# A change to a kernel

A Trainium2 kernel in raw Bass. Each change is traced through the code before it is run; then its result is given, and at the end why.

## The inputs

The reference program's inputs, by name, type and shape:

~~~text
x: float32 [12500, 256]
src: int32 [212500]
dst: int32 [212500]
L0_gnn_W: float32 [8, 256, 32]
L0_gnn_a_src: float32 [8, 32, 1]
L0_gnn_a_dst: float32 [8, 32, 1]
L0_ffn_Wr: float32 [256, 8]
L0_ffn_br: float32 [8]
L0_ffn_W1: float32 [8, 256, 256]
L0_ffn_b1: float32 [8, 256]
L0_ffn_g1: float32 [8, 256]
L0_ffn_be1: float32 [8, 256]
L0_ffn_m1: float32 [8, 256]
L0_ffn_v1: float32 [8, 256]
L0_ffn_W2: float32 [8, 256, 256]
L0_ffn_b2: float32 [8, 256]
L0_ffn_g2: float32 [8, 256]
L0_ffn_be2: float32 [8, 256]
L0_ffn_m2: float32 [8, 256]
L0_ffn_v2: float32 [8, 256]
L0_ffn_Wo: float32 [8, 256, 256]
L0_ffn_bo: float32 [8, 256]
L1_gnn_weight: float32 [512, 256]
L1_gnn_bias: float32 [256]
L1_ffn_gate_w: float32 [256, 8]
L1_ffn_gate_b: float32 [8]
L1_ffn_w1: float32 [8, 256, 1024]
L1_ffn_b1: float32 [8, 1024]
L1_ffn_w2: float32 [8, 1024, 256]
L1_ffn_b2: float32 [8, 256]
~~~

## The kernel

This version passes the check below. Parts that the changes do not touch are left out, as marked.

~~~python
import math
from contextlib import ExitStack
import concourse.bass as bass
from concourse import mybir
FP32 = mybir.dt.float32
BF16 = mybir.dt.bfloat16
F32R = mybir.dt.float32r
I32 = mybir.dt.int32
U32 = mybir.dt.uint32
ALU = mybir.AluOpType
ACT = mybir.ActivationFunctionType
AX = mybir.AxisListType
ADD, SUB, MUL, MAX, MIN = ALU.add, ALU.subtract, ALU.mult, ALU.max, ALU.min
REDUCE_MAX = bass.bass_isa.ReduceOp.max
P = 128
N = 12500
D = 256
KB = D // P
# ... lines 19 to 21 left out
NX = 8
LN_EPS, BN_EPS, ATT_EPS = 1e-5, 1e-3, 1e-10
LEAK = 0.2
NT = -(-N // P)
# ... lines 26 to 28 left out
NG = NT // GT
assert NG * GT == NT and NG % 2 == 0
ET = -(-E // P)
ETAIL = E - (ET - 1) * P
RB = -(-ET // P)
CH = 6
HT = CH // 2
CE = CH * P
RING = 4
MINC = 2
PADR = -(-(CE * (MINC + RING) + P) // P)
EROWS = RB * P + PADR
NOWHERE = 1 << 14
VT = 128
HUGE = 1e30
NA = D + H
NV = NA + 1
ND = 2 * H + 1
# ... lines 47 to 53 stand in the diff
FILL = -(-NX * SLOTS // (NT // GM * P))
XW = 2 * D + 2
# ... lines 56 to 62 stand in the diff
        def sem(ctx, name, pool_dma=False):
            if pool_dma:
                return top.enter_context(nc.semaphore(name))
            one = ctx.enter_context(nc.semaphore(name))
            of_phase.append(one)
            return one
        of_phase = []
        def phase(program, *args):
            with ExitStack() as ctx:
                program(nc, *args, ctx, sem, sbuf, psum)
                with nc.Block() as block:
                    @block.gpsimd
                    def _(gp):
                        for one in of_phase:
                            gp.sem_clear(one)
                of_phase.clear()
        def sbuf(ctx, name, shape, dt=FP32):
            return ctx.enter_context(nc.sbuf_tensor(name, shape, dt))
        def psum(ctx, name, shape=(P, 512), dt=FP32):
            return ctx.enter_context(nc.psum_tensor(name, list(shape), dt))
        k = {}
        k["void"] = scratch["void"]
        k["void_rows"] = iter(range(VOID))
        k["ident"] = sbuf(top, "ident", [P, P])
# ... lines 87 to 101 left out
def first_turn(eng, k, one, count=1):
    for _ in range(count):
        n = next(k["void_rows"])
        eng.dma_start(k["void"][n:n + 1, :], k["ident"][0:1, 0:16]).then_inc(one, 16)
def prepare(nc, a, k, scratch, ctx, sem, sbuf, psum):
# ... lines 107 to 125 left out
    row = sbuf(ctx, "visit_row", [1, 2 * P])
# ... lines 127 to 131 left out
    ps = psum(ctx, "ps_p")
    def s_(name):
        return sem(ctx, "p_" + name)
    padded, loaded, consts, floats, turned = map(s_, ("padded", "loaded", "consts", "floats", "turned"))
    reduced, written, spread, dve, tiles_ok = map(s_, ("reduced", "written", "spread", "dve", "tiles_ok"))
    listed, span_ok = map(s_, ("listed", "span_ok"))
    fetched = [sem(ctx, f"p_fetched{i}", pool_dma=True) for i in range(2)]
    full = RB * P * P
    with nc.Block() as block:
        @block.gpsimd
        def _(gp):
# ... lines 143 to 148 left out
            gp.memset(k["ident"][:, :], 0.0).then_inc(consts, 1)
# ... lines 150 to 158 left out
            for i in range(2):
                gp.indirect_dma_start(out=edge_i[:, i, :], out_offset=None,
                                      in_=scratch["dst_p"].rearrange("(r c) -> r c", c=P),
                                      in_offset=bass.IndirectOffsetOnAxis(ap=tiles_i[:, i:i + 1], axis=0)).then_inc(fetched[i], 16)
        @block.sync
        def _(sp):
            sp.wait_ge(padded, 4)
            r = ET - 1 - (RB - 1) * P
            for name in ("dst", "src"):
                e = a[name]
                sp.dma_start(raw[name][:, 0:RB - 1, :],
                             e[0:(RB - 1) * P * P].rearrange("(b r c) -> r b c", r=P, c=P)).then_inc(loaded, 16)
                sp.dma_start(raw[name][0:r, RB - 1, :],
                             e[(RB - 1) * P * P:(ET - 1) * P].rearrange("(r c) -> r c", c=P)).then_inc(loaded, 16)
                sp.dma_start(raw[name][r:r + 1, RB - 1, 0:ETAIL],
                             e[(ET - 1) * P:E].rearrange("(r c) -> r c", r=1)).then_inc(loaded, 16)
            sp.wait_ge(loaded, 96)
# ... lines 176 to 184 left out
            for i, to in enumerate((lows, highs)):
                sp.dma_start(to[:, :], ends_d[i:i + 1, :].to_broadcast([P, RB * P])).then_inc(spread, 16)
            sp.wait_ge(listed, 64)
        @block.vector
        def _(v):
            n = [0]
            def step(ins):
                n[0] += 1
                ins.then_inc(dve, 1)
                v.wait_ge(dve, n[0])
            v.wait_ge(loaded, 96)
            nc.vector.tensor_copy(dst_f[:, :, :], raw["dst"][:, :, :]).then_inc(floats, 1)
            v.wait_ge(floats, 1)
            nc.vector.tensor_reduce(ends[:, 0, :], dst_f[:, :, :], AX.X, MIN).then_inc(reduced, 1)
            nc.vector.tensor_reduce(ends[:, 1, :], dst_f[:, :, :], AX.X, MAX).then_inc(reduced, 1)
# ... lines 200 to 240 left out
        def _(pe):
            pe.wait_ge(consts, 8)
            pe.wait_ge(span_ok, 1)
            nc.tensor.transpose(ps[0:1, 0:P], span[:, 0:1], k["ident"][:, :])
            nc.tensor.transpose(ps[0:1, P:2 * P], span[:, 1:2], k["ident"][:, :]).then_inc(turned, 1)
def project_attention(nc, a, k, scratch, ctx, sem, sbuf, psum):
# ... lines 247 to 257 left out
    xT = [sbuf(ctx, f"xT1_{i}", [P, D]) for i in range(2)]
    gmax = [sbuf(ctx, f"gmax{i}", [P, H]) for i in range(2)]
    zb = sbuf(ctx, "shift_z", [P, NT, H])
    ps_t = [psum(ctx, f"ps1_t{i}") for i in range(2)]
    ps_h = [psum(ctx, f"ps1_h{i}") for i in range(2)]
    w_in = sem(ctx, "a_w_in")
# ... lines 264 to 274 left out
    xT_ok = sem(ctx, "a_xT")
    prod = sem(ctx, "a_prod")
    h_ok = sem(ctx, "a_h_ok")
# ... lines 278 to 282 left out
    passed = sem(ctx, "a_passed")
# ... lines 284 to 287 left out
        for par in range(2):
            body(NG - 2 + par, NG // 2 - 1, par, par == 1)
    def rows(dram, g, n=GT):
        return dram[bass.ds(g * (GT * P), n * P), :].rearrange("(t p) f -> p t f", p=P)
    with nc.Block() as block:
        @block.sync
        def _(sp):
# ... lines 295 to 299 left out
            def load(g, i, par, last):
                sp.wait_ge(x_free[par], i * 16 + 16)
                if not last:
                    sp.dma_start(xg[par][:, :, :], rows(a["x"], g)).then_inc(x_in[par], 16)
                else:
                    sp.dma_start(xg[par][:, 0:GT - 1, :], rows(a["x"], g, GT - 1)).then_inc(x_in[par], 16)
                    sp.wait_ge(x_in[par], 16 * (i + 1))
                    sp.dma_start(xg[par][0:TAIL, GT - 1, :], a["x"][(NT - 1) * P:N, :]).then_inc(x_in[par], 16)
            groups(sp, load)
        @block.vector
        def _(v):
# ... lines 311 to 348 left out
        def _(gp):
# ... lines 350 to 361 left out
        def _(pe):
# ... lines 363 to 388 left out
        def _(s):
# ... lines 390 to 415 left out
def hold(eng, passed):
    eng.sem_inc(passed, 1)
class Gather:
    def __init__(self, nc, k, scratch, table, width, tag, ctx, sem, sbuf):
        self.nc, self.k, self.scratch, self.table, self.tag = nc, k, scratch, table, tag
        self.rows = sbuf(ctx, f"{tag}_ring", [P, RING * CH, width])
# ... lines 422 to 425 left out
        self.ready = sem(ctx, f"{tag}_ready")
        self.free = sem(ctx, f"{tag}_free")
        self.passed = sem(ctx, f"{tag}_passed")
    def stage(self, sp):
        k, g_ = self.k, self
        def chunk(g, e0):
            sp.wait_ge(g_.free, g + 1)
            for to, name in ((g_.src, "src_p"), (g_.dst, "dst_p")):
                sp.dma_start(to[:, bass.ds(g % RING, 1), :].rearrange("p x c -> p (x c)"),
                             g_.scratch[name][bass.ds(e0, CE)].rearrange("(p c) -> p c", c=CH)).then_inc(g_.staged, 16)
            sp.wait_ge(g_.staged, g * 32 + 32)
        done = sp.alloc_register(f"{g_.tag}_sp_done")
        edge = sp.alloc_register(f"{g_.tag}_sp_edge")
        sp.reg_mov(done, 0)
        with sp.Fori(0, NT) as n:
            count = sp.value_load(k["visits"][0:1, bass.ds(n + VT, 1)], min_val=MINC, max_val=ET)
# ... lines 442 to 471 left out
def node_tiles(eng, k, name, start, first_chunk, chunk, end):
    done = eng.alloc_register(name)
    eng.reg_mov(done, 0)
    def tile(n, par, half):
        count = eng.value_load(k["visits"][0:1, bass.ds(n + VT, 1)], min_val=MINC, max_val=ET)
        start(n, par)
        first_chunk(0 if half is None else eng.snap(done, min_val=1, max_val=NT * ET), n, par, half)
# ... lines 479 to 487 left out
    end(eng.snap(done, min_val=1, max_val=NT * ET), 1)
def node_numbers(nc, k, v, node_no, nodes_ok, passed):
    for par in range(2):
        nc.vector.tensor_scalar(node_no[par][:, :], k["iota"][:, :], float((par - 2) * P), None, ADD).then_inc(nodes_ok, 1)
    def start(n, par):
        v.wait_ge(nodes_ok, n + 1)
        nc.vector.tensor_scalar(node_no[par][:, :], node_no[par][:, :], float(2 * P), None, ADD).then_inc(nodes_ok, 1)
        v.wait_ge(nodes_ok, n + 3)
        hold(v, passed)
# ... lines 497 to 504 left out
def nothing(*args):
    pass
class Split:
    def __init__(self, sbuf, ctx, name, shape):
        self.high = sbuf(ctx, name + "_high", shape, F32R)
        self.low = sbuf(ctx, name + "_low", shape, F32R)
    def lower(self, nc, full, *index):
        high, low = self.at(*index)
        return nc.vector.tensor_tensor(low, full, high.bitcast(FP32), SUB)
    def at(self, *index):
        index = (slice(None),) + index
        return self.high[index], self.low[index]
def products_of(nc, out, pairs):
    steps = [(x, y, i, j) for i, j in ((0, 1), (1, 0), (0, 0)) for x, y in pairs]
    for n, (x, y, i, j) in enumerate(steps):
        last = nc.tensor.matmul(out, x[i], y[j], start=n == 0, stop=n == len(steps) - 1)
    return last
def attention_edges(nc, k, scratch, ctx, sem, sbuf, psum):
# ... lines 523 to 526 left out
    ident = sbuf(ctx, "ea_ident", [P, P], BF16)
    w = sbuf(ctx, "ea_w", [P, CH, H])
    NR = ND + 1
    rows = sbuf(ctx, "ea_rows", [P, NT, NR])
# ... lines 531 to 540 left out
    ps_t = [psum(ctx, f"ea_t{i}") for i in range(2)]
# ... lines 542 to 544 left out
    nodes_ok, S1_ok, T_ok, ST_ok, S2_ok, E_ok, summed = map(s_, ("nodes", "S1_ok", "T_ok", "ST_ok", "S2_ok", "E_ok", "summed"))
# ... lines 546 to 552 left out
    with nc.Block() as block:
        @block.sync
        def _(sp):
            gat.stage(sp)
        @block.gpsimd
        def _(gp):
            gat.gather(gp)
        @block.vector
        def _(v):
# ... lines 562 to 564 left out
            nc.vector.tensor_copy(ident[:, :], k["ident"][:, :]).then_inc(ones_ok, 1)
# ... lines 566 to 616 left out
            def chunk(g, n, par):
                build(g, n, par)
                weigh(g)
                scores(g)
                release(g)
# ... lines 622 to 626 left out
        def _(pe):
# ... lines 628 to 630 left out
            def turn(g):
                for b in range(2):
                    pe.wait_ge(S1_ok, g * 2 + (b + 1))
                    hold(pe, gat.passed)
                    for j in range(HT):
                        last = nc.tensor.matmul(ps_t[b][:, j * P:(j + 1) * P],
                                                half_of(g, b)[:, j:j + 1, :].rearrange("p x n -> p (x n)"), ident[:, :],
                                                start=True, stop=True)
                    last.then_inc(T_ok, 1)
# ... lines 640 to 666 left out
            def chunk(g, n, par):
                turn(g)
                add_up(g, 0, par)
                hand_out(g, n)
                add_up(g, 1, par)
# ... lines 672 to 677 left out
        def _(s):
# ... lines 679 to 684 left out
            def chunk(g, n, par):
                for b in range(2):
                    s.wait_ge(T_ok, g * 2 + (b + 1))
                    nc.scalar.copy(ST[:, b * HT:(b + 1) * HT, :].rearrange("p t n -> p (t n)"), ps_t[b][:, 0:HT * P])\
                        .then_inc(ST_ok, 1)
                s.wait_ge(dl_ok, g + 1)
                nc.scalar.activation(w[:, :, :], lk[:, :, :], ACT.Exp).then_inc(w_ok, 1)
                for b in range(2):
                    s.wait_ge(summed, g * 2 + (b + 3))
                    hold(s, gat.passed)
                    nc.scalar.copy(S2[:, b * HT:(b + 1) * HT, :], half_of(g, b)).then_inc(S2_ok, 1)
                s.wait_ge(w_ok, g + 1)
                nc.scalar.copy(V[:, :, D:NA], w[:, :, :]).then_inc(wV_ok, 1)
# ... lines 698 to 713 left out
def mean_edges(nc, k, scratch, ctx, sem, sbuf, psum):
# ... lines 715 to 723 left out
    with nc.Block() as block:
        @block.sync
        def _(sp):
            gat.stage(sp)
        @block.gpsimd
        def _(gp):
            gat.gather(gp)
        @block.vector
        def _(v):
            start = node_numbers(nc, k, v, node_no, nodes_ok, gat.passed)
            def chunk(g, n, par):
                v.wait_ge(gat.staged, g * 32 + 32)
                for b in range(2):
                    v.wait_ge(summed, g * 2 + (b + 1))
                    incidence(nc, v, gat, S[:, b * HT:(b + 1) * HT, :], node_no, g, b, par).then_inc(S_ok, 1)
# ... lines 739 to 742 left out
        def _(pe):
# ... lines 744 to 748 left out
            def chunk(g, n, par):
                pe.wait_ge(gat.ready, g + 1)
                for b in range(2):
                    pe.wait_ge(S_ok, g * 2 + (b + 1))
                    for j in range(b * HT, (b + 1) * HT):
                        last = nc.tensor.matmul(ps_acc[par][:, 0:D], S[:, j, :],
                                                gat.slot(g, j).rearrange("p x f -> p (x f)"), start=False, stop=False)
                    last.then_inc(summed, 1)
                pe.wait_ge(summed, g * 2 + 4)
                pe.sem_inc(gat.free, 1)
# ... lines 759 to 785 left out
        self.n, self.half, self.par = n, half, par
    def next(self):
        return Group(self.n + 1, self.half + self.par, 1 - self.par)
    def prev(self):
        return Group(self.n - 1, self.half - 1 + self.par, 1 - self.par)
def mixture(nc, a, k, scratch, ctx, sem, sbuf, psum):
# ... lines 792 to 809 left out
    pair = range(2)
# ... lines 811 to 817 left out
    XT = [Split(sbuf, ctx, f"mXT{i}", [P, KB, T2]) for i in pair]
# ... lines 819 to 839 left out
    w_in, bn_in, bn_T, bn_copied, bn_eps, bn_pow, bn_sub, bn_ok = map(s_, (
# ... lines 841 to 845 left out
    T_ok, XT_ok, lg_ps, lg_ok, lm_ok, ls_in, le_ok, ls_ok, lr_ok, wg_ok = map(s_, (
        "T_ok", "XT_ok", "lg_ps", "lg_ok", "lm_ok", "ls_in", "le_ok", "ls_ok", "lr_ok", "wg_ok"))
    wT_ps, wT_ok, bo_ps, acc_ok = map(s_, ("wT_ps", "wT_ok", "bo_ps", "acc_ok"))
    p1_ok, h1_ok, p2_ok, h2_ok, y_ps, y_ok = map(s_, ("p1_ok", "h1_ok", "p2_ok", "h2_ok", "y_ps", "y_ok"))
    T2_ok, XT2_ok, pr_ps, pr_ok = map(s_, ("T2_ok", "XT2_ok", "pr_ps", "pr_ok"))
    x2_out = [s_(f"x2_out{i}") for i in pair]
    passed, filled, fill_ok = map(s_, ("passed", "filled", "fill_ok"))
    h1_high = s_("h1_high")
    W_stage = [s_(f"W_stage{i}") for i in pair]
    W_high, W_low, XT_low, XT2_low, h1_low, h2_low = map(s_, ("W_high", "W_low", "XT_low", "XT2_low", "h1_low", "h2_low"))
# ... lines 856 to 866 left out
    def stage_part(n):
        W, name, e = stages[n]
        return (slice(e, e + 2),) if name else ()
    def rows(dram, q):
        return dram[bass.ds(q.n * T2, T2), :].rearrange("(t p) f -> p t f", p=P)
    with nc.Block() as block:
        @block.sync
        def _(sp):
# ... lines 875 to 878 left out
            def load(q):
                sp.wait_ge(g_free, q.n + 1)
                sp.dma_start(U[q.par][:, :, :], rows(scratch["agg_a"], q)).then_inc(g_in[q.par], 16)
                sp.dma_start(R[q.par][:, :, :], rows(scratch["resid_a"], q)).then_inc(g_in[q.par], 16)
# ... lines 883 to 916 left out
        def _(gp):
# ... lines 918 to 944 left out
        def _(v):
# ... lines 946 to 970 left out
            def low(x, full, ready, at, done):
# ... lines 972 to 1107 left out
        def _(pe):
            pe.wait_ge(bn_in, 160)
            nc.tensor.transpose(psT[:, 0:5 * NB], bn_rows[0][:, :], k["ident"][0:5 * NB, 0:5 * NB]).then_inc(bn_T, 1)
            nc.tensor.transpose(psR[:, 0:5 * NB], bn_rows[1][:, :], k["ident"][0:5 * NB, 0:5 * NB]).then_inc(bn_T, 1)
# ... lines 1112 to 1114 left out
            def turn(q, x, count, done):
                pe.wait_ge(xl_ok, count * GM)
                for b in range(KB):
                    for j in range(GM):
                        last = nc.tensor.transpose(psT[:, b * T2 + j * P:b * T2 + (j + 1) * P], x[:, j, b * P:(b + 1) * P],
                                                   k["ident"][:, :])
                last.then_inc(done, 1)
# ... lines 1122 to 1131 left out
                    last = nc.tensor.transpose(psR[0:NX, j * P:(j + 1) * P], wg[q.par][:, j, :], k["ident"][:, :])
# ... lines 1133 to 1138 left out
            def layer1(q, e):
                pe.wait_ge(h1_ok, q.n * NX + (e + 1))
                for m in range(KB):
                    last = products_of(nc, ps1[e % 2][:, m * T2:(m + 1) * T2],
                                       [(W1.at(e, b, slice(m * P, (m + 1) * P)), XT[q.par].at(b)) for b in range(KB)])
                last.then_inc(p1_ok, 1)
            def layer2(q, e):
                pe.wait_ge(h1_ok, q.n * NX + (e + 1) + 2)
                pe.wait_ge(h2_ok, q.n * NX + (e + 1))
                pe.wait_ge(h1_low, q.n * NX + (e + 3))
                for m in range(KB):
                    last = products_of(nc, ps2[e % 2][:, m * T2:(m + 1) * T2],
                                       [(W2.at(e, b, slice(m * P, (m + 1) * P)), h1[e % 2].at(b)) for b in range(KB)])
                last.then_inc(p2_ok, 1)
# ... lines 1153 to 1204 left out
        def _(s):
# ... lines 1206 to 1215 left out
            def relu(ps, parts, layer, ready, done, lowered, q, e):
                s.wait_ge(ready, q.n * NX + (e + 1))
                s.wait_ge(lowered, q.n * NX + (e + 1))
                for m in range(KB):
                    c = e * KB + m
                    for part in parts:
                        last = nc.scalar.activation(part[:, m, :], ps[e % 2][:, m * T2:(m + 1) * T2], ACT.Relu,
                                                    bias=bn_b[layer][:, c:c + 1], scale=bn_s[layer][:, c:c + 1])
# ... lines 1224 to 1266 left out
def route(nc, a, k, scratch, out, ctx, sem, sbuf, psum):
    pair = range(2)
    Wg = sbuf(ctx, "rWg", [P, KB, NX])
    gb = sbuf(ctx, "rgb", [P, NX])
    bias = sbuf(ctx, "rbias", [P, D])
# ... lines 1272 to 1279 left out
    tok = [sbuf(ctx, f"tok{i}", [P, GT]) for i in pair]
# ... lines 1281 to 1291 left out
    xT = [sbuf(ctx, f"rxT{i}", [P, D]) for i in pair]
# ... lines 1293 to 1295 left out
    first = sbuf(ctx, "rfirst", [P, GT])
# ... lines 1297 to 1303 left out
    ps_t = [psum(ctx, f"r_ps_t{i}") for i in pair]
# ... lines 1305 to 1308 left out
    w_in, const, rdeg_ok, tok_ok = map(s_, ("w_in", "const", "rdeg_ok", "tok_ok"))
# ... lines 1310 to 1313 left out
    st_ok, mv_ok, ve_ok, rs_ok, xl_ok, T_ok, xT_ok, lg_ps = map(s_, (
        "st_ok", "mv_ok", "ve_ok", "rs_ok", "xl_ok", "T_ok", "xT_ok", "lg_ps"))
    dv, le_in, le_ok, oh_ok, cum_ps, slot_ok, pr_ok = map(s_, ("dv", "le_in", "le_ok", "oh_ok", "cum_ps", "slot_ok", "pr_ok"))
    tot_ps, tot_ok, passed = map(s_, ("tot_ps", "tot_ok", "passed"))
    def groups(eng, body):
        for par in range(2):
# ... lines 1320 to 1323 left out
        for par in range(2):
            body(NG - 2 + par, NG // 2 - 1, par, par == 1)
    def rows(dram, g, n=GT):
        return dram[bass.ds(g * (GT * P), n * P), :].rearrange("(t p) f -> p t f", p=P)
    with nc.Block() as block:
        @block.sync
        def _(sp):
# ... lines 1331 to 1333 left out
            def load(g, i, par, last):
                sp.wait_ge(g_free, g + 1)
                sp.dma_start(AG[par][:, :, :], rows(scratch["agg_b"], g)).then_inc(g_in[par], 16)
                sp.dma_start(TP[par][:, :, :], rows(scratch["top_b"], g)).then_inc(g_in[par], 16)
                sp.dma_start(X2[par][:, :, :], rows(scratch["x2"], g)).then_inc(g_in[par], 16)
            groups(sp, load)
        @block.gpsimd
        def _(gp):
# ... lines 1342 to 1351 left out
            def body(g, i, par, last):
# ... lines 1353 to 1366 left out
                for j in range(GT):
                    gp.indirect_dma_start(out=scratch["buf"], out_offset=bass.IndirectOffsetOnAxis(ap=slot_i[par][:, j:j + 1], axis=0),
                                          in_=XR[par][:, j, :], in_offset=None,
                                          bounds_check=NX * SLOTS - 1, oob_is_err=False).then_inc(sent[par], 16)
            gp.wait_ge(w_in, 48)
# ... lines 1372 to 1375 left out
        def _(v):
# ... lines 1377 to 1379 left out
            nc.vector.tensor_scalar(rdeg[:, :], k["deg"][:, :], 1.0, None, MAX).then_inc(rdeg_ok, 1)
            for par in pair:
                nc.vector.tensor_scalar(tok[par][:, :], tok_i[:, :], float((par - 2) * GT * P), None, ADD).then_inc(tok_ok, 1)
# ... lines 1383 to 1385 left out
            v.wait_ge(w_in, 48)
            v.wait_ge(tok_ok, 4)
            v.sem_inc(oh_ok, 1)
            def body(g, i, par, last):
                v.wait_ge(g_in[par], i * 48 + 48)
                for j in range(GT):
                    nc.vector.scalar_tensor_tensor(AG[par][:, j, :], AG[par][:, j, :], rdeg[:, bass.ds(g * GT + j, 1)],
                                                   TP[par][:, j, :], MUL, ADD).then_inc(o_ok, 1)
# ... lines 1394 to 1398 left out
                for j in range(GT):
                    nc.vector.scalar_tensor_tensor(XR[par][:, j, D:2 * D], AG[par][:, j, :], rn[par][:, j:j + 1],
                                                   X2[par][:, j, :], MUL, ADD).then_inc(x3_ok, 1)
                v.wait_ge(x3_ok, g * GT + GT)
                v.sem_inc(g_free, 1)
# ... lines 1404 to 1409 left out
                nc.vector.tensor_scalar(tok[par][:, :], tok[par][:, :], float(2 * GT * P), None, ADD).then_inc(pr_ok, 1)
                v.wait_ge(rs_ok, g + 1)
                for j in range(GT):
                    nc.vector.tensor_scalar(XR[par][:, j, 0:D], XR[par][:, j, D:2 * D], mv[par][:, j, 0:1],
                                            rs[par][:, j:j + 1], SUB, MUL).then_inc(xl_ok, 1)
# ... lines 1415 to 1420 left out
                def step(ins):
                    n[0] += 1
                    ins.then_inc(dv, 1)
                    v.wait_ge(dv, g * STEPS + n[0])
# ... lines 1425 to 1428 left out
                nc.vector.tensor_tensor(lg[:, :, :], lg[:, :, :], wide(lm[:, :]), SUB).then_inc(le_in, 1)
# ... lines 1430 to 1433 left out
                step(nc.vector.tensor_reduce(lm[:, :], lg[:, :, :], AX.X, MAX))
                step(nc.vector.tensor_tensor(eq[:, :, :], lg[:, :, :], wide(lm[:, :]), ALU.is_equal))
                step(nc.vector.tensor_tensor(eq[:, :, :], eq[:, :, :], less(), MUL))
                step(nc.vector.tensor_reduce(first[:, :], eq[:, :, :], AX.X, MIN))
                step(nc.vector.tensor_tensor(oh[:, :, :], less(), wide(first[:, :]), ALU.is_equal))
# ... lines 1439 to 1443 left out
                nc.vector.tensor_copy(XR[par][:, :, 2 * D + 1], tok[par][:, :]).then_inc(tok_ok, 1)
                v.wait_ge(cum_ps, g + 1)
                step(nc.vector.tensor_tensor(eq[:, :, :], ps_c[:, 0:GT * NX].rearrange("p (t e) -> p t e", t=GT),
                                             oh[:, :, :], MUL))
                nc.vector.tensor_copy(before_[:, 0, :], before_[:, GT, :]).then_inc(oh_ok, 1)
                step(nc.vector.tensor_reduce(pos[:, :], eq[:, :, :], AX.X, ADD))
                step(nc.vector.tensor_scalar(over[:, :], pos[:, :], float(CAP), float(FAR), ALU.is_ge, MUL))
                step(nc.vector.scalar_tensor_tensor(pos[:, :], pos[:, :], float(NX * SLOTS), over[:, :], ADD, ADD))
                v.wait_ge(tok_ok, g + 5)
                nc.vector.scalar_tensor_tensor(slot_i[par][:, :], first[:, :], float(SLOTS), pos[:, :], MUL, ADD)\
# ... lines 1454 to 1456 left out
            nc.vector.tensor_scalar(cf[:, :], ps_l[0:1, 0:NX], float(CAP), 1.0 / TC, MIN, MUL).then_inc(tot_ok, 1)
            v.wait_ge(tot_ok, 1)
            nc.vector.tensor_scalar(cf[:, :], cf[:, :], 0.5 - 0.5 / TC, None, ADD).then_inc(tot_ok, 1)
            v.wait_ge(tot_ok, 2)
            nc.vector.tensor_scalar(k["chunks"][:, :], cf[:, :], 1.0, None, MAX).then_inc(tot_ok, 1)
        @block.tensor
        def _(pe):
            pe.wait_ge(w_in, 48)
            pe.wait_ge(tok_ok, 4)
            def body(g, i, par, last):
                for j in range(GT + 1):
                    if j < GT:
                        pe.wait_ge(xl_ok, g * GT + (j + 1))
                        if j >= 2:
                            pe.wait_ge(xT_ok, g * GT + (j - 1))
                        for b in range(KB):
                            last_i = nc.tensor.transpose(ps_t[j % 2][:, b * P:(b + 1) * P],
                                                         XR[par][:, j, b * P:(b + 1) * P], k["ident"][:, :])
                        last_i.then_inc(T_ok, 1)
                    if j:
                        pe.wait_ge(xT_ok, g * GT + j)
                        for b in range(KB):
                            last_i = nc.tensor.matmul(ps_l[:, (j - 1) * NX:j * NX], xT[(j - 1) % 2][:, b * P:(b + 1) * P],
# ... lines 1480 to 1490 left out
        def _(s):
            s.sem_inc(ss_ok, 1)
            for par in pair:
                first_turn(s, k, x_out[par])
            def body(g, i, par, last):
                for j in range(GT):
                    s.wait_ge(o_ok, g * GT + (j + 1))
                    s.wait_ge(ss_ok, g * GT + (j + 1))
                    nc.scalar.activation(sq[:, :], AG[par][:, j, :], ACT.Square, accum_out=ss[par][:, j:j + 1])\
                        .then_inc(ss_ok, 1)
                s.wait_ge(x3_ok, g * GT + GT)
                if not last:
                    s.dma_start(rows(out, g), XR[par][:, :, D:2 * D]).then_inc(x_out[par], 16)
                else:
                    s.dma_start(rows(out, g, GT - 1), XR[par][:, 0:GT - 1, D:2 * D]).then_inc(x_out[par], 16)
                    s.dma_start(out[(NT - 1) * P:N, :], XR[par][0:TAIL, GT - 1, D:2 * D]).then_inc(x_out[par], 16)
                for j in range(GT):
                    s.wait_ge(T_ok, g * GT + (j + 1))
                    nc.scalar.copy(xT[j % 2][:, :], ps_t[j % 2][:, 0:D]).then_inc(xT_ok, 1)
                s.wait_ge(le_in, g + 1)
                nc.scalar.activation(lg[:, :, :], lg[:, :, :], ACT.Exp).then_inc(le_ok, 1)
            groups(s, body)
            s.wait_ge(x_out[0], 16 * (NG // 2 + 1))
# ... lines 1514 to 1529 stand in the diff
    odd = sbuf(ctx, "xodd", [P, CT, D], I32)
# ... lines 1531 to 1586 stand in the diff
                    gp.indirect_dma_start(out=out, out_offset=bass.IndirectOffsetOnAxis(ap=tok[:, j:j + 1], axis=0),
                                          in_=YR[:, j, :], in_offset=None,
# ... lines 1589 to 1692 stand in the diff
        "L1_gnn_weight", "L1_gnn_bias", "L1_ffn_gate_w", "L1_ffn_gate_b",
        "L1_ffn_w1", "L1_ffn_b1", "L1_ffn_w2", "L1_ffn_b2"]
_SCRATCH = {"tab_a": (NP, NA), "resid_a": (NP, D), "agg_a": (NP, NV), "x2": (NP, D), "top_b": (NP, D),
            "tab_b": (NP, D), "agg_b": (NP, D), "buf": (NT // GM * FILL * P, XW),
            "void": (VOID, 16)}
_INT_SCRATCH = {"src_p": (EROWS * P,), "dst_p": (EROWS * P,)}
def kernel(**inputs):
    import numpy as _np
    import concourse.bacc as _bacc
    from concourse.bass_utils import run_bass_kernel_spmd as _run
    nc = _bacc.Bacc("TRN2", target_bir_lowering=False, num_devices=1)
    arrays, args = {}, {}
    for name in _INS:
        x = _np.ascontiguousarray(inputs[name])
        arrays[f"in_{name}_dram"] = x
        args[name] = nc.dram_tensor(f"in_{name}_dram", x.shape, mybir.dt.from_np(x.dtype), kind="ExternalInput").ap()
    scratch = {n: nc.dram_tensor(n, s, FP32, kind="Internal").ap() for n, s in _SCRATCH.items()}
    scratch.update({n: nc.dram_tensor(n, s, I32, kind="Internal").ap() for n, s in _INT_SCRATCH.items()})
# ... lines 1711 to 1714 left out
~~~

## The check

Each version is built for the chip and then run in the instruction-level simulator with its race detector on. The run must end, and the outputs must be finite and agree with the reference within bounds. A version can fail by a data race, a semaphore race, a deadlock, NaN or inf, wrong values, a read of memory that it has not written, or a refusal by the build. The simulator fills memory that was never written with NaN and refuses most reads of bytes that still belong to an earlier tile. The race detector takes semaphore waits and drains, with what follows from them, as order. Queue order serves between TensorE's matmuls and transposes, except in the row-tile case below; on another engine it does not order a compute instruction's write after an earlier compute instruction's read, whatever the distance. It also counts as data races, when nothing orders them, two engines on one PSUM bank and 32-partition quadrant, reads included; two matmuls from different row tiles of one tiling mode into one bank and quadrant; and two Pool instructions in which different Q7 cores both read or both write the same 16 partitions, the cores being counted from each operand's start partition. A wait on an engine's compute instruction covers its earlier compute instructions. Most reads of SBUF or PSUM bytes last written under another tensor's name are refused, padding included.

## Change 1, to the kernel above

~~~diff
--- before.py
+++ after.py
@@ -47,7 +47,7 @@
 FH = 1024
 FB = FH // P
 CAP = max(1, math.ceil(1.25 * N / NX))
-TC = 512
+TC = 256
 CT = TC // P
 SLOTS = -(-CAP // TC) * TC
 GM = 2
@@ -56,7 +56,7 @@
 FAR = 1 << 16
 BIGGEST = 3.4028234663852886e38
 NN_INF = 1e4
-VOID = 16
+VOID = 24
 def build(nc, a, out, scratch):
     top = ExitStack()
     with top:
@@ -1514,16 +1514,22 @@
             s.wait_ge(x_out[1], 16 * (NG // 2 + 2))
 def experts(nc, a, k, scratch, out, ctx, sem, sbuf, psum):
     pair = range(2)
-    w1 = [sbuf(ctx, f"xw1{i}", [P, KB, FH]) for i in pair]
-    w2 = [sbuf(ctx, f"xw2{i}", [P, FB, D]) for i in pair]
-    b2 = [sbuf(ctx, f"xb2{i}", [P, D]) for i in pair]
+    WF = KB * FH + FB * D
+    PIECES = 8
+    WP = WF // PIECES
+    RH = 4
+    AHEAD = 2
+    stage = [sbuf(ctx, f"xw_stage{i}", [P, WF]) for i in pair]
+    W = [Split(sbuf, ctx, f"xw{i}", [P, WF]) for i in pair]
+    b2 = sbuf(ctx, "xb2", [P, NX, D])
     b1r = sbuf(ctx, "xb1r", [NX * FB, P])
     b1T = sbuf(ctx, "xb1T", [P, NX * FB])
     b1 = [sbuf(ctx, f"xb1{i}", [P, FB]) for i in pair]
     XN = sbuf(ctx, "xXN", [P, CT, D])
-    XB = sbuf(ctx, "xXB", [P, CT, XW - D])
-    xT = sbuf(ctx, "xxT", [P, KB, TC])
-    hid = sbuf(ctx, "xhid", [P, FB, TC])
+    XB = sbuf(ctx, "xXB", [P, 2, CT, XW - D])
+    XT = Split(sbuf, ctx, "xxT", [P, KB, TC])
+    hid = Split(sbuf, ctx, "xhid", [P, RH, TC])
+    hid_full = sbuf(ctx, "xhid_full", [P, RH, TC])
     Y = sbuf(ctx, "xY", [P, CT, D])
     C = sbuf(ctx, "xC", [P, CT, D])
     Z = sbuf(ctx, "xZ", [P, CT, D])
@@ -1531,56 +1537,74 @@
     num = sbuf(ctx, "xnum", [P, CT, D])
     YR = sbuf(ctx, "xYR", [P, CT, D])
     tok = sbuf(ctx, "xtok", [P, CT], I32)
-    ps_t = [psum(ctx, f"x_ps_t{i}") for i in pair]
-    ps_h = [psum(ctx, f"x_ps_h{i}") for i in pair]
-    ps_y = [psum(ctx, f"x_ps_y{i}") for i in pair]
+    ps_t = psum(ctx, "x_ps_t")
+    ps_h = [psum(ctx, f"x_ps_h{i}") for i in range(RH)]
+    ps_y = [psum(ctx, f"x_ps_y{i}") for i in range(CT)]
     def s_(name):
         return sem(ctx, "x_" + name)
-    b_in, b_T, b_ok, bc_ok = map(s_, ("b_in", "b_T", "b_ok", "bc_ok"))
+    b_in, b_T, b_ok, bc_ok, b2_in, blank = map(s_, ("b_in", "b_T", "b_ok", "bc_ok", "b2_in", "blank"))
     w_in = [s_(f"w_in{i}") for i in pair]
-    n_in, n_free, r_in, r_free = map(s_, ("n_in", "n_free", "r_in", "r_free"))
-    T_ok, xT_ok, h_ps, h_ok, y_ps, y_ok = map(s_, ("T_ok", "xT_ok", "h_ps", "h_ok", "y_ps", "y_ok"))
+    W_high, W_low, n_in, r_in, r_free = map(s_, ("W_high", "W_low", "n_in", "r_in", "r_free"))
+    T_ok, xT_high, xT_low = map(s_, ("T_ok", "xT_high", "xT_low"))
+    h_ps, h_ok, h_low, l2_ok, y_ps, y_ok = map(s_, ("h_ps", "h_ok", "h_low", "l2_ok", "y_ps", "y_ok"))
     dv, row_ok, row_free, passed = map(s_, ("dv", "row_ok", "row_free", "passed"))
     sent = sem(ctx, "x_sent", pool_dma=True)
     STEPS = 8
+    MOST = NX * SLOTS // TC + 1
+    def w1_at(par, part, b, m):
+        return W[par].at()[part][:, b * FH + m * P:b * FH + (m + 1) * P]
+    def w2_at(par, part, m):
+        return W[par].at()[part][:, KB * FH + m * D:KB * FH + (m + 1) * D]
+    def piece(x, n):
+        return x[:, n * WP:(n + 1) * WP]
     def all_experts(eng, name, before, chunk, after):
         done = eng.alloc_register(name)
         eng.reg_mov(done, 0)
         row = eng.alloc_register(name + "_row")
-        def one(e, i, par, last):
+        def here():
+            return eng.snap(done, min_val=0, max_val=MOST), eng.snap(row, min_val=0, max_val=(MOST - 2) * TC)
+        def step():
+            eng.reg_add(done, done, 1)
+            eng.reg_add(row, row, TC)
+        def one(e, i, par, left):
             count = eng.value_load(k["chunks"][0:1, bass.ds(e, 1)], min_val=1, max_val=SLOTS // TC)
-            g = eng.snap(done, min_val=0, max_val=NX * SLOTS // TC)
-            before(e, i, par, g)
             eng.reg_mov(row, e * SLOTS)
-            with eng.Fori(0, count):
-                g = eng.snap(done, min_val=0, max_val=NX * SLOTS // TC)
-                chunk(g, eng.snap(row, min_val=0, max_val=(NX * SLOTS // TC - 1) * TC), par)
-                eng.reg_add(done, done, 1)
-                eng.reg_add(row, row, TC)
-            if not last:
-                after(e, i, par, eng.snap(done, min_val=0, max_val=NX * SLOTS // TC))
-        with eng.Fori(0, NX // 2 - 1) as i:
+            before(e, i, par, eng.snap(done, min_val=0, max_val=MOST))
+            chunk(*here(), e, par, left > 0)
+            step()
+            with eng.Fori(1, count):
+                chunk(*here(), e, par, False)
+                step()
+            after(e, i, par, left)
+        with eng.Fori(0, NX // 2 - 2) as i:
             for par in range(2):
-                one(i * 2 + par, i, par, False)
-        for par in range(2):
-            one(NX - 2 + par, NX // 2 - 1, par, True)
+                one(i * 2 + par, i, par, 9)
+        for n in range(4):
+            one(NX - 4 + n, NX // 2 - 2 + n // 2, n % 2, 3 - n)
         return done
     def nothing(*args):
         pass
     with nc.Block() as block:
         @block.sync
         def _(sp):
-            def chunk(g, row, par):
-                rows = scratch["buf"][bass.ds(row, TC), :].rearrange("(t p) f -> p t f", p=P)
-                sp.wait_ge(n_free, g + 1)
-                sp.dma_start(XN[:, :, :], rows[:, :, 0:D]).then_inc(n_in, 16)
+            sp.dma_start(b1r[:, :], a["L1_ffn_b1"].rearrange("e (m p) -> (e m) p", p=P)).then_inc(b_in, 16)
+            sp.dma_start(b2[:, :, :], a["L1_ffn_b2"].rearrange("(x e) d -> x e d", x=1).to_broadcast([P, NX, D])).then_inc(b2_in, 16)
+            first_turn(sp, k, r_in)
+            def rows(row):
+                return scratch["buf"][bass.ds(row, TC), :].rearrange("(t p) f -> p t f", p=P)
+            def chunk(g, row, e, par, first):
+                sp.wait_ge(T_ok, g + 1)
+                sp.dma_start(XN[:, :, :], rows(row)[:, :, 0:D]).then_inc(n_in, 16)
                 sp.wait_ge(r_free, g + 1)
-                sp.dma_start(XB[:, :, :], rows[:, :, D:XW]).then_inc(r_in, 16)
-            all_experts(sp, "x_sp", nothing, chunk, nothing)
+                sp.dma_start(XB[:, bass.ds(g % 2, 1), :, :].rearrange("p x t f -> p (x t) f"), rows(row)[:, :, D:XW]).then_inc(r_in, 16)
+            done = all_experts(sp, "x_sp", nothing, chunk, nothing)
+            g = sp.snap(done, min_val=1, max_val=MOST)
+            sp.wait_ge(T_ok, g + 1)
+            sp.dma_start(XN[:, :, :], rows(0)[:, :, 0:D]).then_inc(n_in, 16)
         @block.gpsimd
         def _(gp):
             gp.sem_inc(row_free, 1)
-            def chunk(g, row, par):
+            def chunk(g, row, e, par, first):
                 gp.wait_ge(row_ok, g + 1)
                 hold(gp, passed)
                 for j in range(CT):
@@ -1589,104 +1613,180 @@
                                           bounds_check=N - 1, oob_is_err=False).then_inc(sent, 16)
                 gp.wait_ge(sent, g * (16 * CT) + 16 * CT)
                 gp.sem_inc(row_free, 1)
-            all_experts(gp, "x_pool", nothing, chunk, nothing)
+            done = all_experts(gp, "x_pool", nothing, chunk, nothing)
+            chunk(gp.snap(done, min_val=1, max_val=MOST), None, None, None, False)
         @block.vector
         def _(v):
+            v.sem_inc(y_ok, 1)
+            nc.vector.memset(Y[:, :, :], 0.0).then_inc(blank, 1)
+            nc.vector.memset(XB[:, 1, :, :], float(FAR)).then_inc(blank, 1)
+            v.wait_ge(b_T, 1)
+            nc.vector.tensor_copy(b1T[:, :], ps_t[:, 0:NX * FB]).then_inc(b_ok, 1)
+            v.wait_ge(blank, 2)
             v.sem_inc(r_free, 1)
-            v.sem_inc(y_ok, 2)
-            v.wait_ge(b_T, 1)
-            nc.vector.tensor_copy(b1T[:, :], ps_t[0][:, 0:NX * FB]).then_inc(b_ok, 1)
-            def before(e, i, par, g):
-                v.wait_ge(w_in[par], i * 48 + 48)
-                hold(v, passed)
-            def chunk(g, row, par):
+            def lower(par, n, ready):
+                v.wait_ge(W_high, ready)
+                high, low = W[par].at()
+                nc.vector.tensor_tensor(piece(low, n), piece(stage[par], n), piece(high, n).bitcast(FP32), SUB).then_inc(W_low, 1)
+            def turned_low(at):
+                v.wait_ge(xT_high, at)
+                nc.vector.tensor_tensor(XT.low[:, :, :], ps_t[:, :].rearrange("p (b t) -> p b t", b=KB),
+                                        XT.high[:, :, :].bitcast(FP32), SUB).then_inc(xT_low, 1)
+            def finish(g):
                 n = [0]
                 def step(ins):
                     n[0] += 1
                     ins.then_inc(dv, 1)
                     v.wait_ge(dv, g * STEPS + n[0])
+                def xb(lo, hi):
+                    return XB[:, bass.ds((g + 1) % 2, 1), :, lo:hi].rearrange("p x t f -> p (x t) f")
                 v.wait_ge(r_in, g * 16 + 16)
-                for j in range(CT):
-                    v.wait_ge(y_ps, g * CT + (j + 1))
-                    nc.vector.tensor_tensor(Y[:, j, :], ps_y[j % 2][:, 0:D], b2[par][:, :], ADD).then_inc(y_ok, 1)
-                v.wait_ge(y_ok, g * CT + CT + 2)
-                step(nc.vector.tensor_tensor(Y[:, :, :], Y[:, :, :], XB[:, :, D:D + 1].to_broadcast([P, CT, D]), MUL))
-                step(nc.vector.tensor_scalar(C[:, :, :], Y[:, :, :], -BIGGEST, BIGGEST, MAX, MIN))
-                step(nc.vector.tensor_tensor(odd[:, :, :], C[:, :, :], Y[:, :, :], ALU.not_equal))
-                step(nc.vector.tensor_tensor(num[:, :, :], Y[:, :, :], Y[:, :, :], ALU.is_equal))
-                step(nc.vector.tensor_scalar(Z[:, :, :], C[:, :, :], -NN_INF, NN_INF, MAX, MIN))
-                step(nc.vector.tensor_tensor(Z[:, :, :], Z[:, :, :], num[:, :, :], MUL))
+                yield step(nc.vector.tensor_tensor(Y[:, :, :], Y[:, :, :], xb(D, D + 1).to_broadcast([P, CT, D]), MUL))
+                yield step(nc.vector.tensor_scalar(C[:, :, :], Y[:, :, :], -BIGGEST, BIGGEST, MAX, MIN))
+                yield step(nc.vector.tensor_tensor(odd[:, :, :], C[:, :, :], Y[:, :, :], ALU.not_equal))
+                yield step(nc.vector.tensor_tensor(num[:, :, :], Y[:, :, :], Y[:, :, :], ALU.is_equal))
+                yield step(nc.vector.tensor_scalar(Z[:, :, :], C[:, :, :], -NN_INF, NN_INF, MAX, MIN))
+                yield step(nc.vector.tensor_tensor(Z[:, :, :], Z[:, :, :], num[:, :, :], MUL))
                 hold(v, passed)
-                step(nc.vector.copy_predicated(C[:, :, :], odd[:, :, :], Z[:, :, :]))
+                yield step(nc.vector.copy_predicated(C[:, :, :], odd[:, :, :], Z[:, :, :]))
                 v.wait_ge(row_free, g + 1)
-                step(nc.vector.tensor_copy(tok[:, :], XB[:, :, D + 1]))
-                nc.vector.tensor_tensor(YR[:, :, :], C[:, :, :], XB[:, :, 0:D], ADD).then_inc(row_ok, 1)
+                step(nc.vector.tensor_copy(tok[:, :], xb(D + 1, D + 2).rearrange("p t f -> p (t f)")))
+                nc.vector.tensor_tensor(YR[:, :, :], C[:, :, :], xb(0, D), ADD).then_inc(row_ok, 1)
                 v.wait_ge(row_ok, g + 1)
                 v.sem_inc(r_free, 1)
-            all_experts(v, "x_dve", before, chunk, nothing)
+                yield
+            for n in range(PIECES):
+                lower(0, n, n + 1)
+            turned_low(1)
+            v.wait_ge(b2_in, 16)
+            def chunk(g, row, e, par, first):
+                last = finish(g)
+                for m in range(FB):
+                    v.wait_ge(h_ok, g * FB + (m + 1))
+                    hold(v, passed)
+                    nc.vector.tensor_tensor(hid.low[:, m % RH, :], hid_full[:, m % RH, :],
+                                            hid.high[:, m % RH, :].bitcast(FP32), SUB).then_inc(h_low, 1)
+                    if first:
+                        lower(1 - par, m, (e + 1) * PIECES + (m + 1))
+                    next(last)
+                turned_low(g + 2)
+                v.wait_ge(y_ps, g + 2)
+                hold(v, passed)
+                for j in range(CT):
+                    ins = nc.vector.tensor_tensor(Y[:, j, :], ps_y[j][:, 0:D], b2[:, bass.ds(e, 1), :].rearrange("p x d -> p (x d)"), ADD)
+                ins.then_inc(y_ok, 1)
+                v.wait_ge(y_ok, g + 2)
+            done = all_experts(v, "x_dve", nothing, chunk, nothing)
+            for _ in finish(v.snap(done, min_val=1, max_val=MOST)):
+                pass
         @block.tensor
         def _(pe):
-            pe.sem_inc(n_free, 1)
+            pe.sem_inc(T_ok, 1)
+            pe.sem_inc(y_ps, 1)
+            pe.sem_inc(l2_ok, RH)
             pe.wait_ge(b_in, 16)
-            nc.tensor.transpose(ps_t[0][:, 0:NX * FB], b1r[:, :], k["ident"][0:NX * FB, 0:NX * FB]).then_inc(b_T, 1)
+            nc.tensor.transpose(ps_t[:, 0:NX * FB], b1r[:, :], k["ident"][0:NX * FB, 0:NX * FB]).then_inc(b_T, 1)
             pe.wait_ge(b_ok, 1)
-            def before(e, i, par, g):
-                pe.wait_ge(w_in[par], i * 48 + 48)
-                hold(pe, passed)
-            def chunk(g, row, par):
-                pe.wait_ge(n_in, g * 16 + 16)
+            def turn(loaded):
+                pe.wait_ge(n_in, loaded)
                 for b in range(KB):
                     for j in range(CT):
-                        last = nc.tensor.transpose(ps_t[b][:, j * P:(j + 1) * P], XN[:, j, b * P:(b + 1) * P], k["ident"][:, :])
-                    last.then_inc(T_ok, 1)
-                pe.wait_ge(T_ok, g * KB + KB)
-                pe.sem_inc(n_free, 1)
-                pe.wait_ge(xT_ok, g * KB + KB)
-                for m in range(FB):
-                    pe.wait_ge(h_ok, g * FB + (m + 1))
-                    for b in range(KB):
-                        last = nc.tensor.matmul(ps_h[m % 2][:, :], w1[par][:, b, m * P:(m + 1) * P], xT[:, b, :],
-                                                start=b == 0, stop=b == KB - 1)
-                    last.then_inc(h_ps, 1)
-                pe.wait_ge(h_ok, g * FB + FB + 2)
+                        last = nc.tensor.transpose(ps_t[:, b * TC + j * P:b * TC + (j + 1) * P], XN[:, j, b * P:(b + 1) * P],
+                                                   k["ident"][:, :])
+                last.then_inc(T_ok, 1)
+            def before(e, i, par, g):
+                pe.wait_ge(W_low, e * PIECES + PIECES)
+                hold(pe, passed)
+            def layer1(par, m):
+                steps = [(x, y, b) for b in range(KB) for x, y in ((0, 1), (1, 0), (0, 0))]
+                for n, (x, y, b) in enumerate(steps):
+                    last = nc.tensor.matmul(ps_h[m % RH][:, 0:TC], w1_at(par, x, b, m), XT.at(b)[y],
+                                            start=n == 0, stop=n == len(steps) - 1)
+                last.then_inc(h_ps, 1)
+            def layer2(g, par, m):
+                pe.wait_ge(h_low, g * FB + (m + 1))
+                if m == 0:
+                    pe.wait_ge(y_ok, g + 1)
+                hold(pe, passed)
                 for j in range(CT):
-                    pe.wait_ge(y_ok, g * CT + (j + 1))
-                    for b in range(FB):
-                        last = nc.tensor.matmul(ps_y[j % 2][:, 0:D], hid[:, b, j * P:(j + 1) * P], w2[par][:, b, :],
-                                                start=b == 0, stop=b == FB - 1)
-                    last.then_inc(y_ps, 1)
+                    for n, (x, y) in enumerate(((0, 1), (1, 0), (0, 0))):
+                        last = nc.tensor.matmul(ps_y[j][:, 0:D], hid.at(m % RH, slice(j * P, (j + 1) * P))[x], w2_at(par, y, m),
+                                                start=m == 0 and n == 0, stop=m == FB - 1 and n == 2)
+                last.then_inc(l2_ok, 1)
+            def chunk(g, row, e, par, first):
+                pe.wait_ge(xT_low, g + 1)
+                hold(pe, passed)
+                for m in range(FB + AHEAD):
+                    if m < FB:
+                        layer1(par, m)
+                    if m == FB - 1:
+                        turn(g * 16 + 32)
+                    if m >= AHEAD:
+                        layer2(g, par, m - AHEAD)
+                pe.wait_ge(l2_ok, g * FB + FB + RH)
+                pe.sem_inc(y_ps, 1)
+            turn(16)
             all_experts(pe, "x_pe", before, chunk, nothing)
         @block.scalar
         def _(s):
-            s.sem_inc(h_ok, 2)
-            s.dma_start(b1r[:, :], a["L1_ffn_b1"].rearrange("e (m p) -> (e m) p", p=P)).then_inc(b_in, 16)
             def load(e, par):
-                s.dma_start(w1[par][:, :, :], a["L1_ffn_w1"][bass.ds(e, 1), :, :].rearrange("x (k p) f -> p (x k) f", p=P))\
-                    .then_inc(w_in[par], 16)
-                s.dma_start(w2[par][:, :, :], a["L1_ffn_w2"][bass.ds(e, 1), :, :].rearrange("x (m p) f -> p (x m) f", p=P))\
-                    .then_inc(w_in[par], 16)
-                s.dma_start(b2[par][:, :], a["L1_ffn_b2"][bass.ds(e, 1), :].to_broadcast([P, D])).then_inc(w_in[par], 16)
+                w1 = stage[par][:, 0:KB * FH].rearrange("p (k f) -> p k f", k=KB)
+                w2 = stage[par][:, KB * FH:WF].rearrange("p (m f) -> p m f", m=FB)
+                s.dma_start(w1, a["L1_ffn_w1"][bass.ds(e, 1), :, :].rearrange("x (k p) f -> p (x k) f", p=P)).then_inc(w_in[par], 16)
+                s.dma_start(w2, a["L1_ffn_w2"][bass.ds(e, 1), :, :].rearrange("x (m p) f -> p (x m) f", p=P)).then_inc(w_in[par], 16)
+            def raise_(par, n):
+                nc.scalar.copy(piece(W[par].high, n), piece(stage[par], n)).then_inc(W_high, 1)
+            def turned_high(at):
+                s.wait_ge(T_ok, at)
+                nc.scalar.copy(XT.high[:, :, :].rearrange("p b t -> p (b t)"), ps_t[:, :]).then_inc(xT_high, 1)
             load(0, 0)
             load(1, 1)
+            s.wait_ge(w_in[0], 32)
+            for n in range(PIECES):
+                raise_(0, n)
+            s.wait_ge(W_low, PIECES)
+            load(2, 0)
             s.wait_ge(b_ok, 1)
+            turned_high(2)
             def before(e, i, par, g):
-                s.wait_ge(h_ok, g * FB + 2)
+                s.wait_ge(h_ok, g * FB + 1)
                 hold(s, passed)
                 nc.scalar.copy(b1[par][:, :], b1T[:, bass.ds(e * FB, FB)]).then_inc(bc_ok, 1)
                 s.wait_ge(bc_ok, e + 1)
-            def chunk(g, row, par):
-                for b in range(KB):
-                    s.wait_ge(T_ok, g * KB + (b + 1))
-                    nc.scalar.copy(xT[:, b, :], ps_t[b][:, :]).then_inc(xT_ok, 1)
+                if par == 0:
+                    s.wait_ge(w_in[1], i * 32 + 32)
+                else:
+                    s.wait_ge(w_in[0], i * 32 + 64)
+                s.wait_ge(y_ps, g + 1)
+                hold(s, passed)
+            def before_last(e, i, par, g):
+                s.wait_ge(h_ok, g * FB + 1)
+                hold(s, passed)
+                nc.scalar.copy(b1[par][:, :], b1T[:, bass.ds(e * FB, FB)]).then_inc(bc_ok, 1)
+                s.wait_ge(bc_ok, e + 1)
+            def start(e, i, par, g):
+                if isinstance(e, int) and e == NX - 1:
+                    before_last(e, i, par, g)
+                else:
+                    before(e, i, par, g)
+            def chunk(g, row, e, par, first):
                 for m in range(FB):
                     s.wait_ge(h_ps, g * FB + (m + 1))
-                    nc.scalar.activation(hid[:, m, :], ps_h[m % 2][:, :], ACT.Relu, bias=b1[par][:, m:m + 1])\
-                        .then_inc(h_ok, 1)
-            def after(e, i, par, g):
-                s.wait_ge(y_ok, g * CT + 2)
-                hold(s, passed)
-                load(e + 2, par)
-            all_experts(s, "x_act", before, chunk, after)
+                    s.wait_ge(l2_ok, g * FB + (m + 1))
+                    hold(s, passed)
+                    for part in (hid.high, hid_full):
+                        ins = nc.scalar.activation(part[:, m % RH, :], ps_h[m % RH][:, 0:TC], ACT.Relu, bias=b1[par][:, m:m + 1])
+                    ins.then_inc(h_ok, 1)
+                    if first:
+                        raise_(1 - par, m)
+                turned_high(g + 3)
+            def after(e, i, par, left):
+                if left > 2:
+                    s.wait_ge(W_low, e * PIECES + 2 * PIECES)
+                    hold(s, passed)
+                    load(e + 3, 1 - par)
+            s.sem_inc(h_ok, 1)
+            all_experts(s, "x_act", start, chunk, after)
 _INS = ["x", "src", "dst", "L0_gnn_W", "L0_gnn_a_src", "L0_gnn_a_dst",
         "L0_ffn_Wr", "L0_ffn_br", "L0_ffn_W1", "L0_ffn_b1", "L0_ffn_g1", "L0_ffn_be1", "L0_ffn_m1", "L0_ffn_v1",
         "L0_ffn_W2", "L0_ffn_b2", "L0_ffn_g2", "L0_ffn_be2", "L0_ffn_m2", "L0_ffn_v2", "L0_ffn_Wo", "L0_ffn_bo",
~~~

### Trace

**Step 1, hunks in order.**
- `TC` goes 512 to 256. This touches `CT`, `SLOTS`, `FILL` and the chunk counts of `route`.
- `VOID` goes 16 to 24, giving more rows for `first_turn`.
- Buffers: `stage`, `W` (Split), a whole `b2`, `XB` with two halves, `XT`/`hid` as Splits, and `hid_full` with `RH=4` slots.
- PSUM: `ps_t` 1, `ps_h` 4, `ps_y` 2.
- Semaphores: `W_high`, `W_low`, `xT_high`, `xT_low`, `h_low`, `l2_ok`, `blank` and `b2_in` are new.
- `all_experts` peels the first chunk; MOST is a new bound.
- The sync, Pool, vector, tensor and scalar programs are rewritten. `finish(g)` runs one chunk late as a generator.

**Step 2, constants.** `CAP` is 1954, so `SLOTS` = 8*256 = 2048, as before. `FILL` is unchanged at 3. The buffer `buf` has 49*3*128 = 18816 rows. The largest `row` is 7*2048 + 7*256 = 16128 = (MOST-2)*TC with MOST = 65, and that read ends at row 16384. In `route`, 256 tokens give 1 + 0.498, which rounds to 1, and 257 give 1.502, which rounds to 2, provided the conversion rounds to nearest. The bounds hold.

**Step 3, space and operands.** WF is 4096 floats, 16 KiB. `stage` takes 32 KiB, `W` 64, `b2` 8, and the rest about 35. That is about 139 KiB plus the shared tables, far from the roughly 208 KiB the Trainium skill's SBUF page gives as usable. PSUM takes seven of eight banks. Each `tensor_tensor` that touches PSUM has one PSUM input. `products` of F32R with F32R already occur in `products_of`. No refusal is visible.

**Step 4, weights.** `load(0,0)` brings `w_in[0]` to 32. ACT waits for 32 and raises eight pieces, so `W_high` is 1..8. DVE `lower(0,n,n+1)` waits for each and brings `W_low` to 8. `load(2,0)` overwrites `stage[0]` only after `s.wait_ge(W_low, PIECES)`. PE waits `W_low >= e*PIECES+PIECES`, which is 8 for e=0. During the first chunk of e=0, ACT raises into `W[1]` and DVE waits `(e+1)*PIECES+(m+1)`, that is 9..16. These counts agree.

**Step 5, the turn.** `T_ok` is 1, then 2 after `turn(16)`. ACT `turned_high(2)` reads `ps_t` and brings `xT_high` to 1. DVE `turned_low(1)` then reads the same bank, ordered after ACT. PE overwrites `ps_t` in chunk g only after `pe.wait_ge(xT_low, g + 1)`. ACT overwrites `XT` at `T_ok >= g+3`, whose transpose follows all of layer 1 on the PE queue. The last extra `XN` load gives `n_in` = 16(G+1), which `turn(g*16+32)` at g=G-1 needs. Closed.

**Step 6, ring of hidden slots.** PE starts `l2_ok` at 4. ACT waits `l2_ok >= g*FB+(m+1)`. At g=0, m=3 it needs 4; at m=4 it needs 5, so layer 2 of m=0 has finished with slot 0. PE layer 2 waits `h_low >= g*FB+(m+1)`, and `h_low` starts at 0, so it waits for the right low half. ACT's reuse of a slot is covered by these lines.

**Step 7, when does DVE know that a hidden slot is written?** The increments of `h_ok` are `s.sem_inc(h_ok, 1)`, just before `all_experts` on ACT, and `ins.then_inc(h_ok, 1)` once per m, after both activations. After activation m of chunk g the value is therefore 1 + g*8 + (m+1). The wait in `before`, `s.wait_ge(h_ok, g * FB + 1)`, agrees: at g=1 it asks 9, one start plus eight activations.

DVE waits `v.wait_ge(h_ok, g * FB + (m + 1))`. At g=0, m=0 it asks 1, and the bare `sem_inc` supplies that. At m=1 it asks 2, which is reached after activation 0. At g=1, m=0 it asks 9, reached after chunk 0's last activation. On every trip the wait is one activation short.

**Step 8, does another wait close the gap?** Before the first trip DVE has done `lower(0,..)`, `turned_low(1)` and `v.wait_ge(b2_in, 16)`. None follows an activation. `hold` only increments `passed`. The `W_high` wait of `lower(1, m, ...)` comes after the subtraction.

ACT's first activation needs `h_ps >= 1`. That needs PE layer 1, which waits `xT_low >= 1`, the increment of DVE's `turned_low`. It also needs the bias copy and `w_in[1]`. Meanwhile ACT's `sem_inc` comes after only the issue of `turned_high(2)` and waits on neither PE nor DVE. DVE can therefore go straight on to
`tensor_tensor(hid.low[:, m % RH, :], hid_full[:, m % RH, :], hid.high[:, m % RH, :].bitcast(FP32), SUB)`
while six matmuls still separate ACT from its first write of `hid_full[:,0]`.

Nobody else writes `hid_full` or `hid.high`: no memset and no DMA. Slot 0's bytes are unwritten under those names at that read; they hold an earlier phase's tensor or the NaN fill. This is not a rare schedule, because the six matmuls and an activation lie between. The later ACT write is also unordered with the read, a data race, but that second access comes after the bad read.

**Step 9, `finish` and `XB`.** There are eight yields for eight `next(last)` calls, and eight `step` calls match `STEPS`. `finish(0)` reads `XB[1]`, set to FAR, so its tokens fall outside `bounds_check=N - 1`. `finish(g)` reads half (g+1)%2, the half that chunk g-1 filled.

The semaphore is another matter. `first_turn(sp, k, r_in)` and chunk 0's `XB` load both add 16 to `r_in`, and `r_free >= 1` does not depend on the first having landed. `finish(0)` waits for 16, which pieces of both can meet. In the steady state, chunk g+1's load is issued after `finish(g)`, which waited only for chunk g-1's load. So loads g and g+1 can be in flight together. The Trainium skill's page on DMA warns that two transfers in flight on one semaphore let an intermediate wait pass early and asks for one semaphore per slot. This is a second fault, a semaphore race, but DVE reaches `r_in` only at `next(last)`, after the subtraction of m=0.

**Step 10, the rest.** `ps_y` is restarted by `start=m == 0 and n == 0` after `y_ok >= g+1`. DVE reads it after `y_ps >= g+2`, which PE raises after `l2_ok` covers the chunk. Pool's `row_ok`/`row_free` counts fit the extra last call. Whether `Fori(1, count)` with count 1 runs no trip is not shown.

**Step 11, weighing.** The first fault met is DVE's read of `hid_full` and `hid.high` slot 0 before any write, certain on the first trip because `h_ok` starts at 1 and the wait asks 1. The same gap is a data race once ACT writes. The shared `r_in` follows. The forecast is a refused read of unwritten or foreign bytes, with a data race as the nearest alternative report.

Verdict before the run: it reads memory that it has not written, or goes out of bounds (chance of passing: 4 in 100).

### Result

The version read memory that it had not written, or went out of bounds.

~~~text
RuntimeError: Attempt to read data for sbuf tensor xhid_full (id: 231) accessed memory that's potentially conflicting with
  - mXM (line 80, 
~~~

## Trying a fix

Steps 7 and 8 found this: the refused tensor `xhid_full` (id 231) is `hid_full`, whose bytes still belong to `mXM` (line 80, then the message is cut). The DVE wait must count the starting increment. Step 9's shared `r_in` is the other premature wait and is mended too.

~~~diff
--- before.py
+++ after.py
@@ -1597,4 +1597,5 @@
                 sp.dma_start(XN[:, :, :], rows(row)[:, :, 0:D]).then_inc(n_in, 16)
                 sp.wait_ge(r_free, g + 1)
+                sp.wait_ge(r_in, g * 16 + 16)
                 sp.dma_start(XB[:, bass.ds(g % 2, 1), :, :].rearrange("p x t f -> p (x t) f"), rows(row)[:, :, D:XW]).then_inc(r_in, 16)
             done = all_experts(sp, "x_sp", nothing, chunk, nothing)
@@ -1663,5 +1664,5 @@
                 last = finish(g)
                 for m in range(FB):
-                    v.wait_ge(h_ok, g * FB + (m + 1))
+                    v.wait_ge(h_ok, g * FB + (m + 2))
                     hold(v, passed)
                     nc.vector.tensor_tensor(hid.low[:, m % RH, :], hid_full[:, m % RH, :],
~~~

With m + 2 the wait includes activation m, and the last one of a chunk reaches 1 + g*8 + 8, so no count is out of reach. Before load g, sync now sees `first_turn` and loads 0 to g-1 landed, exactly what `finish(g)` counts; those transfers depend on nothing later, so no cycle forms. The remaining risk is a fault in the weight or turn handover that the early stop hid. Chance of passing: 77 in 100.

The patched version passed the check.

The passing run confirms the two mended waits together; the `r_in` line was not tried alone, and the patched version was not run on a chip. The patch cures both faults. It gives up the overlap of one `XB` load with the previous one, and sync also issues the next `XN` load only after that wait. One semaphore for each half of `XB` would be another place to mend the second fault.

## Why change 1 failed

The rule is the check's: most reads of SBUF or PSUM bytes last written under another tensor's name are refused, this one among them. Before the change DVE read no hidden values. PE did, and its `pe.wait_ge(h_ok, g * FB + FB + 2)` counted the 2 that `h_ok` started with.

A chip would be harmed too (not run): engines there meet only through semaphores, so `hid.low` would be formed from stale data and enter layer 2.

The second rule concerns `r_in`: an increment that a wait does not count must be ordered after the wait or after the increments that it counts. Before the change DVE waited for chunk g's own load before it raised `r_free` for the next, so one load at a time was in flight. `finish(g)` waits only for the load before, which took that order away.

The trace in hindsight. The forecast was right. Step 7 decided it by counting the start of `h_ok` into DVE's wait, and step 8 showed that nothing else covers the first read.

Step 8 is false in one phrase: ACT's `sem_inc` "comes after only the issue of `turned_high(2)` and waits on neither PE nor DVE". It stands behind ACT's waits for `W_low` 8 and `b_ok` from DVE and `T_ok` 2 from PE. All three precede the first activation, so the finding stands.

Step 9's second fault, loads sharing `r_in`, is absent from the patched version: `sp.wait_ge(r_in, g * 16 + 16)` makes each load follow the previous one's landing. Step 10 left `Fori(1, count)` open and step 2 assumed rounding to nearest; the first message settles neither, and the pass shows no harm from either on the checked inputs.

To carry over. Where a semaphore starts above zero through a bare `sem_inc`, reckon with that start in every wait on it. Unless another wait already orders it, a consumer waiting for item m, counted from 0 with one increment each, must ask the start plus m + 1. A wait for a free slot, such as ACT's on `l2_ok`, leaves the start out on purpose, because the start stands for the slots that are free at first. The first trip shows an omission.
